# A change to a kernel

A Trainium2 kernel in Tile for eight cores. Each change is traced through the code before it is run; then its result is given, and at the end why.

## The inputs

From the reference program:

~~~python
kernel_name = 'mk_adj_resnorm_d1_adj_r2_368dfd'
_drawn_inputs = setup_float32
def setup_float32(seed: int=0):
    np.random.seed(seed)
    _w = jnp.asarray
    def _rec_inputs():
        import jax
        import jax.numpy as jnp
        _gk = jax.random.key(0)
        x = -0.0005963 + 1.001 * jax.random.normal(jax.random.fold_in(_gk, 1), (2048, 256), jnp.float32)
        _a = jax.random.bernoulli(jax.random.fold_in(_gk, 2), 0.0078125, (2048, 2048))
        _a = jnp.logical_or(_a, jnp.swapaxes(_a, -1, -2))
        _a = jnp.logical_or(_a, jnp.eye(2048, dtype=bool))
        _af = _a.astype(jnp.float32)
        adj = _af
        return (x, adj)
    x, adj = _rec_inputs()
    def _L0_gnn_setup():
        import jax, jax.numpy as jnp
        import numpy as np
        N = 3072
        D_IN = 256
        D_OUT = 256
        DENSITY = 0.005
        key = jax.random.key(0)
        ks = jax.random.split(key, 12)
        x = jax.random.normal(ks[0], (N, D_IN), dtype=jnp.float32)
        adj_a = (jax.random.uniform(ks[1], (N, N)) < DENSITY).astype(jnp.float32)
        adj_b = (jax.random.uniform(ks[2], (N, N)) < DENSITY).astype(jnp.float32)
        W_sa = jax.random.normal(ks[3], (D_IN, D_OUT), dtype=jnp.float32) * (1.414 / np.sqrt(D_IN + D_OUT))
        a_sa = jax.random.normal(ks[4], (1, 2 * D_OUT), dtype=jnp.float32) * (1.414 / np.sqrt(1 + 2 * D_OUT))
        stdv = 1.0 / np.sqrt(D_OUT)
        W_gcnb = jax.random.uniform(ks[5], (D_IN, D_OUT), minval=-stdv, maxval=stdv, dtype=jnp.float32)
        b_gcnb = jax.random.uniform(ks[6], (D_OUT,), minval=-stdv, maxval=stdv, dtype=jnp.float32)
        s = 1.0 / np.sqrt(2 * D_IN)
        Wa = jax.random.uniform(ks[7], (1, 2 * D_IN), minval=-s, maxval=s, dtype=jnp.float32)
        ba = jax.random.uniform(ks[8], (1,), minval=-s, maxval=s, dtype=jnp.float32)
        Wb = jax.random.uniform(ks[9], (1, 2 * D_IN), minval=-s, maxval=s, dtype=jnp.float32)
        bb = jax.random.uniform(ks[10], (1,), minval=-s, maxval=s, dtype=jnp.float32)
        return {'x': x, 'adj_a': adj_a, 'adj_b': adj_b, 'W_sa': W_sa, 'a_sa': a_sa, 'W_gcnb': W_gcnb, 'b_gcnb': b_gcnb, 'Wa': Wa, 'ba': ba, 'Wb': Wb, 'bb': bb}
    _L0_gnn_all = _L0_gnn_setup()
    _L0_gnn_in = {k: v for k, v in _L0_gnn_all.items() if k in ('W_sa', 'a_sa', 'W_gcnb', 'b_gcnb', 'Wa', 'ba', 'Wb', 'bb')}
    del _L0_gnn_all
    return {'x': x, 'adj': adj, 'L0_gnn_W_sa': _L0_gnn_in['W_sa'], 'L0_gnn_a_sa': _L0_gnn_in['a_sa'], 'L0_gnn_W_gcnb': _L0_gnn_in['W_gcnb'], 'L0_gnn_b_gcnb': _L0_gnn_in['b_gcnb'], 'L0_gnn_Wa': _L0_gnn_in['Wa'], 'L0_gnn_ba': _L0_gnn_in['ba'], 'L0_gnn_Wb': _L0_gnn_in['Wb'], 'L0_gnn_bb': _L0_gnn_in['bb']}
def setup_float32(seed=0):
    import zlib
    import numpy as np
    out = dict(_drawn_inputs(seed))
    spreads = {}
    factors = {'L0_gnn_a_sa': 5.401, 'L0_gnn_b_gcnb': 8.0, 'L0_gnn_Wa': 4.394}
    for name, (base, spread) in spreads.items():
        noise = np.random.default_rng([zlib.crc32(name.encode()), seed]).standard_normal(out[name].shape)
        drawn = base * np.exp(spread * noise) if base else spread * noise
        out[name] = jnp.asarray(drawn.astype(out[name].dtype))
    for name, factor in factors.items():
        out[name] = (out[name] * factor).astype(out[name].dtype)
    return out
def setup_inputs():
    return {k: jnp.asarray(v).astype(jnp.bfloat16) for k, v in setup_float32(0).items()}
~~~

## The kernel

This version passes the check below.

~~~python
import math
import concourse.bass as bass
import concourse.tile as tile
from concourse import mybir
from concourse.libnrt import ArmIdentity
from concourse.masks import make_identity
from concourse.replica_groups import get_dma_mask_from_physical, logical_to_physical_core_id
BF = mybir.dt.bfloat16
F32 = mybir.dt.float32
ACT = mybir.ActivationFunctionType
ALU = mybir.AluOpType
AX = mybir.AxisListType
P = 128
N = 2048
D = 256
R = 256
NT = N // P
NODE = 128
NWARM = 10
def input_shard_spec():
    return {"adj": (("core_a", "core_b", "hbm"), None)}
def kernel(tc, ins, outs):
    nc = tc.nc
    x, adj = ins["x"], ins["adj"]
    W_sa, a_sa = ins["L0_gnn_W_sa"], ins["L0_gnn_a_sa"]
    W_g, b_g = ins["L0_gnn_W_gcnb"], ins["L0_gnn_b_gcnb"]
    Wa, ba, Wb, bb = (ins["L0_gnn_" + k] for k in ("Wa", "ba", "Wb", "bb"))
    out = outs[0]
    PE, V, S, G = nc.tensor, nc.vector, nc.scalar, nc.gpsimd
    def mm(o, l, r, start=False, stop=False):
        PE.matmul(o, lhsT=l, rhs=r, start=start, stop=stop, skip_group_check=True)
    with (
        tc.sbuf_pool(name="sb", bufs=1) as sb,
        tc.psum_pool(name="ps", bufs=1) as ps,
        tc.manual_schedule(),
    ):
        wsa = sb.tile([P, 2, D], BF, name="wsa")
        acol = sb.tile([P, 4], BF, name="acol")
        arow = sb.tile([1, 2 * D], BF, name="arow")
        xown = sb.tile([P, 2, D], BF, name="xown")
        x_sb = sb.tile([P, NT, D], BF, name="x_sb")
        adj_sb = sb.tile([P, 2, N], BF, name="adj_sb")
        wgx = sb.tile([P, 2, D + 2], BF, name="wgx")
        brow = sb.tile([P, D + 2], BF, name="brow")
        wc = sb.tile([P, 2, 4], BF, name="wc")
        wcol = sb.tile([P, 2, 4], BF, name="wcol")
        slp = sb.tile([P, 2, 2], BF, name="slp")
        ident = sb.tile([P, P], BF, name="ident")
        ones = sb.tile([P, R], BF, name="ones")
        mhalf = sb.tile([P, 2], F32, name="mhalf")
        lneps = sb.tile([P, 1], F32, name="lneps")
        every = [sb.tile([P, 7, D], BF, name=f"every{t}") for t in range(2)]
        mine = [sb.tile([P, D], BF, name=f"mine{t}") for t in range(2)]
        st = sb.tile([P, 2, 9], F32, name="st")
        junk = sb.tile([P, 1], F32, name="junk")
        junk2 = sb.tile([P, 1], F32, name="junk2")
        sro = sb.tile([P, 2], F32, name="sro")
        srg = sb.tile([P, 8, 2], F32, name="srg")
        dhg = [sb.tile([P, 8, D + 2], BF, name=f"dhg{t}") for t in range(2)]
        def load_x(eng, lo, hi):
            eng.dma_start(out=x_sb[:, lo:hi, :], in_=x[P * lo : P * hi, :].rearrange("(t p) d -> p t d", p=P))
        def load_adj(eng, q):
            eng.dma_start(
                out=adj_sb[:, :, 512 * q : 512 * q + 512],
                in_=adj[:, 512 * q : 512 * q + 512].rearrange("(t p) j -> p t j", t=2),
            )
        nc.sync.dma_start(out=wsa[:], in_=W_sa.rearrange("(c p) d -> p c d", p=P))
        load_adj(nc.sync, 0)
        nc.sync.dma_start(out=arow[:], in_=a_sa[:, :])
        pid = S.partition_id()
        S.dma_start(out=xown[:], in_=x[bass.ds(pid * R, R), :].rearrange("(t p) d -> p t d", t=2))
        load_x(nc.sync, 0, 4)
        load_adj(nc.sync, 1)
        load_adj(nc.sync, 2)
        load_x(nc.sync, 4, 6)
        load_x(nc.sync, 6, 8)
        load_x(nc.sync, 8, 10)
        V.memset(ones[:], 1.0)
        V.memset(brow[:], 0.0)
        make_identity(nc, ident[:])
        G.memset(mhalf[:], -0.5)
        G.memset(lneps[:], math.log(1e-5))
        S.activation(junk[:], lneps[:], ACT.Exp)
        for t in range(2):
            V.memset(every[t][:], 0.0)
        V.memset(st[:, :, 6:8], 0.0)
        V.memset(st[:, :, 8:9], 4e-5 * D)
        pm = ps.tile([P, 512], F32, name="pm")
        psl = ps.tile([P, 512], F32, name="psl")
        pT = ps.tile([P, 2, R], F32, name="pT")
        pz = [ps.tile([P, 512], F32, name=f"pz{t}") for t in range(2)]
        def tr_tile(dt, name):
            return ps.tile([P, 1024 if dt == BF else 512], dt, name=name, tag="tr", bufs=3)
        adjT = sb.tile([P, NT, R], BF, name="adjT")
        e1 = sb.tile([P, NT, R], BF, name="e1")
        dm = sb.tile([P, NT, R], BF, name="dm")
        e2 = sb.tile([P, NT, R], BF, name="e2")
        down = sb.tile([P, 2], F32, name="down")
        dho = [sb.tile([P, D + 2], BF, name=f"dho{t}") for t in range(2)]
        xTo = sb.tile([P, 2, R], BF, name="xTo")
        eps = sb.tile([P, 2], F32, name="eps")
        wsaT = sb.tile([P, 2, D], BF, name="wsaT")
        Tb = sb.tile([P, 2, R], BF, name="Tb")
        gate = sb.tile([P, 2, 2], F32, name="gate")
        v1 = sb.tile([P, 2, D], F32, name="v1")
        iga = sb.tile([P, 2], F32, name="iga")
        rs = sb.tile([P, 2], F32, name="rs")
        x2 = sb.tile([P, 2, D], BF, name="x2")
        mv = sb.tile([P, 2, 2], F32, name="mv")
        rstd = sb.tile([P, 2], F32, name="rstd")
        z = [sb.tile([P, D], F32, name=f"z{t}") for t in range(2)]
        th = [sb.tile([P, D], BF, name=f"th{t}") for t in range(2)]
        y = [sb.tile([P, D], BF, name=f"y{t}") for t in range(2)]
        pas = {}
        def warm(n):
            for _ in range(n):
                mm(pz[1][:, 0:R], ones[:, 0:P], ones[:], start=True, stop=True)
        def nsr(j):
            return srg[:, j // 2, j % 2 : j % 2 + 1]
        def adj_transposes(q, lo=0, hi=4, into=None):
            dst = tr_tile(BF, f"pa{q}")[:] if into is None else into
            for u in range(lo, hi):
                pas[4 * q + u] = dst
                j = 4 * q + u
                for t in range(2):
                    PE.transpose(
                        dst[:, u * R + t * P : u * R + t * P + P], adj_sb[:, t, j * P : j * P + P], ident[:]
                    )
        def adj_evac(q, copy, lo=0, hi=4):
            copy(adjT[:, 4 * q + lo : 4 * q + hi, :].rearrange("p t i -> p (t i)"), pas[4 * q + lo][:, R * lo : R * hi])
        def t_mms(q, lo=0, hi=4):
            for j in range(4 * q + lo, 4 * q + hi):
                for c in range(2):
                    mm(pT[:, c, :], x_sb[:, j, c * P : c * P + P], adjT[:, j, :],
                       start=j == 0 and c == 0, stop=j == NT - 1)
        def p_mms(t, par, k, qs=range(4)):
            lo, hi, dst = parts[t][k]
            n = hi - lo + (hi == D)
            for j in (4 * q + 2 * u + par for q in qs for u in range(2)):
                mm(dst[:, 0:n], e2[:, j, t * P : t * P + P], dhg[par][:, j // 2, lo : lo + n],
                   start=j == 0, stop=j == NT - 1)
        def exps(par, qs):
            for j in (4 * q + 2 * u + par for q in qs for u in range(2)):
                S.activation(e1[:, j, :], psl[:, 0:R], ACT.Exp, bias=nsr(j))
        def masks(q):
            js = slice(4 * q, 4 * q + 4)
            V.tensor_scalar(dm[:, js, :], adjT[:, js, :], 0.0, None, op0=ALU.not_equal)
        def mins(par, q, lo=0, hi=R):
            w = (slice(None), slice(4 * q + par, 4 * q + 4, 2), slice(lo, hi))
            V.tensor_tensor(e2[w], e1[w], dm[w], op=ALU.min)
        def own_rows(t):
            if t == 0:
                S.activation(dho[t][:, 0:D], pz[t][:, 0:D], ACT.Copy, scale=down[:, t : t + 1])
            else:
                V.tensor_scalar(dho[t][:, 0:D], pz[t][:, 0:D], down[:, t : t + 1], None, op0=ALU.mult)
            G.tensor_copy(dho[t][:, D : D + 2], down[:, t : t + 1].to_broadcast([P, 2]))
        def spread(t):
            return cc.remote_dma_broadcast_einops(
                dhg[t][:], dho[t][:], remote_sem=cc.sems[1 + t], repeat="R p f -> S p R f"
            )
        with tc.collective(replica_groups=[list(range(8))], shared_outs=[srg[:], dhg[0][:], dhg[1][:]], sems=3) as cc:
            warm(NWARM)
            ptw = tr_tile(BF, "ptw")
            for dc in range(2):
                for kc in range(2):
                    PE.transpose(
                        ptw[:, dc * D + kc * P : dc * D + kc * P + P], wsa[:, kc, dc * P : dc * P + P], ident[:]
                    )
            V.tensor_copy(wsaT[:].rearrange("p a b -> p (a b)"), ptw[:, 0:512])
            adj_transposes(0, 0, 2)
            pac = pm[:, 8:12]
            for c in range(4):
                mm(pac[:, c : c + 1], arow[:, P * c : P * c + P], ones[0:1, 0:1], start=c == 0, stop=True)
            V.tensor_copy(acol[:], pac)
            adj_evac(0, S.copy, 0, 2)
            pxo = [tr_tile(BF, "pxo"), pz[0][:].bitcast(BF)]
            for kc in range(2):
                for t in range(2):
                    PE.transpose(pxo[kc][:, t * P : t * P + P], xown[:, t, kc * P : kc * P + P], ident[:])
            pw = pm[:, 16:20].rearrange("p (k s) -> p k s", k=2)
            for kc in range(2):
                for dc in range(2):
                    mm(pw[:, kc, :], wsaT[:, dc, kc * P : kc * P + P],
                       acol[:].rearrange("p (s c) -> p c s", s=2)[:, dc, :],
                       start=kc == 0 and dc == 0, stop=dc == 1)
            V.tensor_copy(xTo[:, 0, :], pxo[0][:, 0:R])
            V.tensor_scalar(wcol[:, :, 0:2], pw, -0.99, None, op0=ALU.mult)
            V.tensor_copy(xTo[:, 1, :], pxo[1][:, 0:R])
            V.scalar_tensor_tensor(
                wcol[:, :, 2:4], in0=pw, scalar=-0.99, in1=wcol[:, :, 0:2], op0=ALU.mult, op1=ALU.subtract
            )
            V.tensor_scalar(x2[:], xown[:], 2.0, None, op0=ALU.mult)
            V.memset(x_sb[:, 10, 0:1], 0.0)
            adj_transposes(0, 2, 4, into=tr_tile(BF, "pa0b")[:])
            adj_evac(0, S.copy, 2, 4)
            t_mms(0, 0, 1)
            psc = pm[:, 32:36].rearrange("p (t s) -> p t s", t=2)
            for t in range(2):
                for k, (kc, v) in enumerate(((0, 0), (1, 0), (0, 2), (1, 2))):
                    mm(psc[:, t, :], xTo[:, kc, t * P : t * P + P], wcol[:, kc, v : v + 2],
                       start=t == 0 and k == 0, stop=k == 3)
            V.tensor_copy(sro[:], psc[:, :, 1])
            t_mms(0, 1, 2)
            inc = cc.remote_dma_broadcast_einops(srg[:], sro[:], remote_sem=cc.sems[0], repeat="R p f -> S p R f")
            load_x(nc.sync, 10, 12)
            load_adj(nc.sync, 3)
            load_x(nc.sync, 12, 16)
            with nc.allow_non_contiguous_dma(reason="small columns"):
                for g, w in enumerate((Wa, Wb)):
                    nc.sync.dma_start(out=wc[:, g, :], in_=w.rearrange("o (c p) -> p (o c)", p=P))
            for c in range(2):
                nc.sync.dma_start(out=wgx[:, c, 0:D], in_=W_g[c * P : c * P + P, :])
            nc.sync.dma_start(out=brow[0:1, 0:D], in_=b_g.rearrange("(o d) -> o d", o=1))
            for o, src in enumerate((ba, bb)):
                nc.sync.dma_start(out=brow[0:1, D + o : D + o + 1], in_=src.rearrange("(o d) -> o d", o=1))
            V.tensor_copy(slp[:, :, 0], psc[:, :, 0])
            V.tensor_tensor(slp[:, :, 1], psc[:, :, 0], slp[:, :, 0], op=ALU.subtract)
            S.activation(down[:], psc[:, :, 1], ACT.Exp, scale=0.01 / 0.99)
            S.activation(eps[:], psc[:, :, 0], ACT.Exp, bias=lneps[:], scale=-0.01 / 0.99)
            for t in range(2):
                for kc in range(2):
                    mm(pz[t][:, 0:D], xTo[:, kc, t * P : t * P + P], wsa[:, kc, :], start=kc == 0, stop=kc == 1)
            own_rows(0)
            masks(0)
            own_rows(1)
            inc0 = spread(0)
            pa1 = tr_tile(BF, "pa1")[:]
            adj_transposes(1, 0, 2, into=pa1)
            for t in range(2):
                for v in range(2):
                    mm(psl[:, t * P : t * P + P], slp[:, t, v : v + 1].to_broadcast([P, P]), ident[:],
                       start=t == 0 and v == 0, stop=v == 1)
            adj_transposes(1, 2, 4, into=pa1)
            adj_evac(1, V.tensor_copy, 0, 2)
            adj_evac(1, V.tensor_copy, 2, 4)
            cc.wait_inc(cc.sems[0], inc, acquire=[srg[:]])
            exps(0, range(4))
            adj_transposes(2)
            adj_evac(2, V.tensor_copy)
            G.tensor_copy(junk[:], e1[:, 12, 0:1])
            incs = [inc0, spread(1)]
            G.tensor_copy(wgx[:, :, D : D + 2], wc[:, :, 0:2].rearrange("p g c -> p c g"))
            for t in range(2):
                cc.wait_inc(cc.sems[1 + t], incs[t], acquire=[dhg[t][:]])
        with tc.collective(replica_groups=[list(range(8))], shared_outs=[every[0][:], every[1][:]], sems=3) as cc:
            t_mms(0, 2, 4)
            t_mms(1)
            adj_transposes(3)
            t_mms(2)
            masks(1)
            mins(0, 0)
            mins(0, 1)
            adj_evac(3, V.tensor_copy)
            t_mms(3)
            masks(2)
            masks(3)
            mins(0, 2)
            mins(0, 3)
            exps(1, range(4))
            V.tensor_copy(Tb[:].rearrange("p a b -> p (a b)"), pT[:].rearrange("p a b -> p (a b)"))
            for q in range(2):
                mins(1, q)
            for q in range(2, 4):
                mins(1, q, 0, P)
            parts = [
                [(128, 256, pz[0]), (0, 128, pm)],
                [(192, 256, pz[1]), (64, 192, tr_tile(F32, "pl")), (0, 64, psl)],
            ]
            sums = [dst[:, hi - lo : hi - lo + 1] for lo, hi, dst in (parts[0][0], parts[1][0])]
            pv = [tr_tile(F32, f"pv{t}") for t in range(2)]
            def value_bias(t):
                mm(pv[t][:, 0 : D + 2], ones[:, 0:P], brow[:], start=True)
                for c in range(2):
                    mm(pv[t][:, D : D + 2], xTo[:, c, t * P : t * P + P], wc[:, :, 2 + c])
            def gate_mms(t):
                for c in range(2):
                    mm(pv[t][:, D : D + 2], Tb[:, c, t * P : t * P + P], wgx[:, c, D : D + 2], stop=c == 1)
            def value_mms(t):
                n = D if t else D + 2
                for c in range(2):
                    mm(pv[t][:, 0:n], Tb[:, c, t * P : t * P + P], wgx[:, c, 0:n], stop=c == 1)
            def gates():
                for t in range(2):
                    S.activation(gate[:, t, :], pv[t][:, D : D + 2], ACT.Tanh, scale=0.5)
                G.tensor_scalar(gate[:], gate[:], 1.0, 1e-20, op0=ALU.add, op1=ALU.max)
            def value_scale(t):
                S.activation(v1[:, t, :], pv[t][:, 0:D], ACT.Copy, scale=gate[:, t, 1:2])
            for q in range(4):
                if q == 3:
                    for t in range(2):
                        value_bias(t)
                    gate_mms(1)
                    value_mms(0)
                    gates()
                    value_scale(0)
                for k in range(2):
                    p_mms(0, 0, k, (q,))
            for k in range(2):
                p_mms(0, 1, k)
            value_mms(1)
            def seen(t):
                V.tensor_copy(junk2[:], v1[:, t, 0:1])
            def gate_inv():
                V.reciprocal(iga[:], gate[:, :, 0])
            def row_scale(t):
                V.scalar_tensor_tensor(
                    rs[:, t : t + 1], in0=sums[t], scalar=eps[:, t : t + 1], in1=iga[:, t : t + 1],
                    op0=ALU.add, op1=ALU.mult,
                )
            def row_inv(t):
                V.reciprocal(rs[:, t : t + 1], rs[:, t : t + 1])
            def gated(t, k):
                lo, hi, src = parts[t][k]
                V.scalar_tensor_tensor(
                    z[t][:, lo:hi], in0=src[:, 0 : hi - lo], scalar=rs[:, t : t + 1], in1=v1[:, t, lo:hi],
                    op0=ALU.mult, op1=ALU.add,
                )
                S.activation(th[t][:, lo:hi], z[t][:, lo:hi], ACT.Tanh, scale=0.25)
            def norm_y(t):
                V.tensor_tensor(y[t][:], th[t][:], x2[:, t, :], op=ALU.add)
            def norm_aggr(t):
                V.bn_aggr(mv[:, t, :], st[:, t, :])
                if t == 0:
                    G.tensor_tensor(rstd[:, 0:1], mv[:, 0, 1:2], mhalf[:, 0:1], op=ALU.pow)
                else:
                    S.activation(rstd[:, 1:2], mv[:, 1, 1:2], ACT.Abs_reciprocal_sqrt)
            def norm_out(t):
                V.tensor_scalar(
                    mine[t][:], y[t][:], mv[:, t, 0:1], rstd[:, t : t + 1], op0=ALU.subtract, op1=ALU.mult
                )
            def send(t):
                for arm in tc.SwitchCoreId([mybir.EngineType.Pool], n=NODE):
                    rank = arm.logical % 8
                    base = arm.logical - rank
                    if rank == 0:
                        if t == 0:
                            cc.wait_entry_barrier(synchronizes=[every[0][:], every[1][:]])
                        incs = 0
                        for r in range(1, 8):
                            m = get_dma_mask_from_physical(logical_to_physical_core_id(base + r), arm.pa.phys)
                            incs += m.bit_count()
                        cc.wait_inc(cc.sems[t], incs, acquire=[every[t][:]])
                    else:
                        dst = ArmIdentity(logical_to_physical_core_id(base), n=NODE)
                        m = get_dma_mask_from_physical(arm.pa.phys, dst.pa.phys)
                        cc.remote_dma(
                            every[t][:, rank - 1, :], mine[t][:], remote_sem=cc.sems[t], local_sem=cc.sems[2],
                            pid=dst.pa.pnc, routing_id=dst.pa.rid, dma_engine_mask=m,
                        )
            def sends_done():
                for arm in tc.SwitchCoreId([mybir.EngineType.Pool], n=NODE):
                    rank = arm.logical % 8
                    if rank:
                        dst = logical_to_physical_core_id(arm.logical - rank)
                        m = get_dma_mask_from_physical(arm.pa.phys, dst)
                        cc.wait_inc(cc.sems[2], 2 * m.bit_count(), acquire_for_writing=[mine[0][:], mine[1][:]])
            for src in (sro, dho[0], dho[1]):
                G.memset(src[:, 0:1], 0.0)
            mins(1, 2, P, R)
            mins(1, 3, P, R)
            gate_inv()
            for k in range(3):
                for par in range(2):
                    p_mms(1, par, k)
            row_scale(0)
            row_inv(0)
            seen(0)
            gated(0, 0)
            gated(0, 1)
            value_scale(1)
            row_scale(1)
            norm_y(0)
            row_inv(1)
            V.bn_stats(st[:, 0, 0:6], y[0][:])
            gated(1, 0)
            norm_aggr(0)
            gated(1, 1)
            gated(1, 2)
            norm_out(0)
            send(0)
            norm_y(1)
            V.bn_stats(st[:, 1, 0:6], y[1][:])
            norm_aggr(1)
            norm_out(1)
            send(1)
            sent = G.memset(junk[:], 0.0)
            sends_done()
        oview = out.rearrange("(r t p) d -> t p r d", t=2, p=P)
        for t in range(2):
            nc.sync.dma_start(out=oview[t, :, 0, :], in_=mine[t][:])
        stores = [nc.sync.dma_start(out=oview[t, :, 1:8, :], in_=every[t][:]) for t in range(2)]
        tc.add_manual_dep(stores[0].ins, sent.ins.name,
            mybir.DependencyInfo(mybir.DependencyClass.Sync, mybir.DependencyReason.DATA), reason="sends first")
~~~

## The check

Each version is built for the chip and then run in the instruction-level simulator with its race detector on. The run must end, and the outputs must be finite and agree with the reference within bounds. A version can fail by a data race, a semaphore race, a deadlock, NaN or inf, wrong values, a read of memory that it has not written, or a refusal by the build. The simulator fills memory that was never written with NaN and refuses most reads of bytes that still belong to an earlier tile. Tile gives a tile its slot at its first write; tiles of one tag take their slots in the order in which the code first writes them, while other ready work may be reordered; a deadlock over slots is found when the kernel is built.

## Change 1, to the kernel above

~~~diff
--- before.py
+++ after.py
@@ -41,7 +41,9 @@
         x_sb = sb.tile([P, NT, D], BF, name="x_sb")
         adj_sb = sb.tile([P, 2, N], BF, name="adj_sb")
         wgx = sb.tile([P, 2, D + 2], BF, name="wgx")
-        brow = sb.tile([P, D + 2], BF, name="brow")
+        brow = sb.tile([P, 2], BF, name="brow")
+        bbc = sb.tile([P, D], BF, name="bbc")
+        wrow = sb.tile([8, P], BF, name="wrow")
         wc = sb.tile([P, 2, 4], BF, name="wc")
         wcol = sb.tile([P, 2, 4], BF, name="wcol")
         slp = sb.tile([P, 2, 2], BF, name="slp")
@@ -75,6 +77,8 @@
         load_x(nc.sync, 4, 6)
         load_x(nc.sync, 6, 8)
         load_x(nc.sync, 8, 10)
+        for g, w in enumerate((Wa, Wb)):
+            nc.sync.dma_start(out=wrow[4 * g : 4 * g + 4, :], in_=w.rearrange("o (c p) -> (o c) p", p=P))
         V.memset(ones[:], 1.0)
         V.memset(brow[:], 0.0)
         make_identity(nc, ident[:])
@@ -204,15 +208,12 @@
             inc = cc.remote_dma_broadcast_einops(srg[:], sro[:], remote_sem=cc.sems[0], repeat="R p f -> S p R f")
             load_x(nc.sync, 10, 12)
             load_adj(nc.sync, 3)
+            nc.sync.dma_start(out=bbc[:], in_=b_g.rearrange("(o d) -> o d", o=1).to_broadcast([P, D]))
             load_x(nc.sync, 12, 16)
-            with nc.allow_non_contiguous_dma(reason="small columns"):
-                for g, w in enumerate((Wa, Wb)):
-                    nc.sync.dma_start(out=wc[:, g, :], in_=w.rearrange("o (c p) -> p (o c)", p=P))
             for c in range(2):
                 nc.sync.dma_start(out=wgx[:, c, 0:D], in_=W_g[c * P : c * P + P, :])
-            nc.sync.dma_start(out=brow[0:1, 0:D], in_=b_g.rearrange("(o d) -> o d", o=1))
             for o, src in enumerate((ba, bb)):
-                nc.sync.dma_start(out=brow[0:1, D + o : D + o + 1], in_=src.rearrange("(o d) -> o d", o=1))
+                nc.sync.dma_start(out=brow[0:1, o : o + 1], in_=src.rearrange("(o d) -> o d", o=1))
             V.tensor_copy(slp[:, :, 0], psc[:, :, 0])
             V.tensor_tensor(slp[:, :, 1], psc[:, :, 0], slp[:, :, 0], op=ALU.subtract)
             S.activation(down[:], psc[:, :, 1], ACT.Exp, scale=0.01 / 0.99)
@@ -245,12 +246,18 @@
         with tc.collective(replica_groups=[list(range(8))], shared_outs=[every[0][:], every[1][:]], sems=3) as cc:
             t_mms(0, 2, 4)
             t_mms(1)
+            pwc = pm[:].bitcast(BF)[:, 0:8]
+            PE.transpose(pwc, wrow[:], ident[0:8, 0:8])
             adj_transposes(3)
             t_mms(2)
             masks(1)
             mins(0, 0)
             mins(0, 1)
-            adj_evac(3, V.tensor_copy)
+            V.tensor_copy(wc[:].rearrange("p g c -> p (g c)"), pwc)
+            pv = [tr_tile(F32, "pv0"), tr_tile(F32, "pv1")]
+            V.tensor_copy(pv[1][:, 0:D], bbc[:])
+            for lo in (0, 2):
+                adj_evac(3, V.tensor_copy, lo, lo + 2)
             t_mms(3)
             masks(2)
             masks(3)
@@ -267,37 +274,39 @@
                 [(192, 256, pz[1]), (64, 192, tr_tile(F32, "pl")), (0, 64, psl)],
             ]
             sums = [dst[:, hi - lo : hi - lo + 1] for lo, hi, dst in (parts[0][0], parts[1][0])]
-            pv = [tr_tile(F32, f"pv{t}") for t in range(2)]
-            def value_bias(t):
-                mm(pv[t][:, 0 : D + 2], ones[:, 0:P], brow[:], start=True)
-                for c in range(2):
-                    mm(pv[t][:, D : D + 2], xTo[:, c, t * P : t * P + P], wc[:, :, 2 + c])
+            def value_bias():
+                mm(pv[0][:, 0:D], ident[:], bbc[:], start=True)
+                for t in range(2):
+                    cols = pv[0][:, D + 2 * t : D + 2 * t + 2]
+                    mm(cols, ones[:, 0:P], brow[:])
+                    for c in range(2):
+                        mm(cols, xTo[:, c, t * P : t * P + P], wc[:, :, 2 + c])
             def gate_mms(t):
                 for c in range(2):
-                    mm(pv[t][:, D : D + 2], Tb[:, c, t * P : t * P + P], wgx[:, c, D : D + 2], stop=c == 1)
+                    mm(pv[0][:, D + 2 * t : D + 2 * t + 2], Tb[:, c, t * P : t * P + P], wgx[:, c, D : D + 2])
             def value_mms(t):
                 n = D if t else D + 2
                 for c in range(2):
                     mm(pv[t][:, 0:n], Tb[:, c, t * P : t * P + P], wgx[:, c, 0:n], stop=c == 1)
             def gates():
-                for t in range(2):
-                    S.activation(gate[:, t, :], pv[t][:, D : D + 2], ACT.Tanh, scale=0.5)
+                S.activation(
+                    gate[:].rearrange("p t g -> p (t g)"), pv[0][:, D : D + 4], ACT.Tanh, scale=0.5
+                )
                 G.tensor_scalar(gate[:], gate[:], 1.0, 1e-20, op0=ALU.add, op1=ALU.max)
             def value_scale(t):
                 S.activation(v1[:, t, :], pv[t][:, 0:D], ACT.Copy, scale=gate[:, t, 1:2])
             for q in range(4):
-                if q == 3:
-                    for t in range(2):
-                        value_bias(t)
-                    gate_mms(1)
-                    value_mms(0)
-                    gates()
-                    value_scale(0)
                 for k in range(2):
                     p_mms(0, 0, k, (q,))
+            value_bias()
+            gate_mms(1)
+            value_mms(0)
+            gates()
+            value_mms(1)
+            for t in range(2):
+                value_scale(t)
             for k in range(2):
                 p_mms(0, 1, k)
-            value_mms(1)
             def seen(t):
                 V.tensor_copy(junk2[:], v1[:, t, 0:1])
             def gate_inv():
@@ -367,7 +376,6 @@
             seen(0)
             gated(0, 0)
             gated(0, 1)
-            value_scale(1)
             row_scale(1)
             norm_y(0)
             row_inv(1)
~~~

### Trace

1. The diff in order:
 - `brow` shrinks to [128, 2]. New SBUF tiles are `bbc` [128, 256] BF and `wrow` [8, 128] BF.
 - Two early loads of Wa and Wb go into `wrow`, on the sync queue.
 - A broadcast load of b_g goes into `bbc`. The two column loads into `wc` and the b_g load into `brow` are removed, and ba and bb now go to `brow[0:1, o]`.
 - In the second collective, `PE.transpose(pwc, wrow[:], ident[0:8, 0:8])` targets PSUM tile `pm`.
 - `V.tensor_copy(wc..., pwc)` is added, `pv` is created earlier under tag "tr", and `V.tensor_copy(pv[1][:, 0:D], bbc[:])` is added. `adj_evac(3)` is split in two.
 - `value_bias`, `gate_mms` and `gates` use `pv[0][:, 256:260]` for all four gate columns.
 - The value work moves after the q loop, and both `value_scale` calls move up.

2. `wrow` loads. For g=0, rows 0..3 take Wa; for g=1, rows 4..7 take Wb. Each w is (1, 512), so `(o c) p` gives 4 rows of 128 and the shapes agree. Row 4g+c, element p, is w_g[128c+p], the value that the old `wc[p, g, c]` held. Every byte of `wrow` is written before the transpose reads it.

3. The transpose. Its input is [8, 128], its identity 8x8, and its output [128, 8] in BF inside `pm`. Column 4g+c maps to `wc[:, g, c]` under `p g c -> p (g c)`. Could it destroy something live in `pm`? The earlier contents there are `pac`, `pw` and `psc`. Their readers, the last being `S.activation(eps[:], psc[:, :, 0], ...)`, precede it in the code, so Tile orders the write after them. The next user is `p_mms(0, 0, 1)`, whose j=0 matmul has start=True and comes after the copy out. This place is clean.

4. Who writes `wc` before each read? The old writer was the pair of DMAs `nc.sync.dma_start(out=wc[:, g, :], ...)` in the first collective, and both are removed. The only writer left is `V.tensor_copy(wc[:].rearrange("p g c -> p (g c)"), pwc)` in the second collective, after `mins(0, 1)`. There are two readers. `value_bias` reads `wc[:, :, 2 + c]` later in the code, which is satisfied. The other reader lies between two hunks and is unchanged:
 `G.tensor_copy(wgx[:, :, D : D + 2], wc[:, :, 0:2].rearrange("p g c -> p c g"))`
 It stands near the end of the first collective, just after `incs = [inc0, spread(1)]`.

5. Could that read be moved behind the new write? Dependencies follow program order, and the kernel runs under `tc.manual_schedule()`. The GpSimd copy precedes the VectorE copy in the code, so the edge between them is write-after-read: the new write waits for the old read, not the reverse. No other line fills `wc`; there is no memset of it. `wc` has its own name in a bufs=1 pool, so no earlier tile filled those bytes on its behalf. The copy therefore reads 4 BF elements per partition that no instruction has written, on every core and every schedule.

6. What follows if the read is let through? `wgx[:, :, 256:258]` has no other writer: the W_g DMAs fill `0:D` only. The values there would be NaN. `gate_mms(1)` and `value_mms(0)`, whose n is 258, multiply them into the gate columns. The unwritten read itself comes first.

7. Slots of tag "tr". First writes run ptw, pa0, pxo, pa0b, pa1, pa2, pa3, then pv1 (the VectorE copy), pv0 (`value_bias`), pl (`p_mms(1, ...)`). With three slots, pv1 follows pa1's release, pv0 follows pa2's, and pl follows pa3's. pa1 and pa2 are evacuated in the first collective, and pa3 by `adj_evac(3)` right after the pv1 write. Does the pv1 copy, sitting ahead of `adj_evac(3)` on VectorE, wait for pa3? It does not, because pa1's slot is free by then. No cycle appears.

8. The seed in pv1. `value_mms(1)` has no start, so it adds only where written-bits are set. Which matmul set them in that bank? Only BF transposes used the "tr" slots before. The Trainium skill's PSUM page says that VectorE writes neither set nor clear the bits, and that a 2-byte transpose clears the bank's bits and was not seen to set them on its own outputs. On that account the first c=0 matmul overwrites the bias seed, and rows with t=1 lose b_g, which is scaled by 8. This is a second fault, of wrong finite values, and it lies later than step 5.

9. pv0. `mm(pv[0][:, 0:D], ident[:], bbc[:], start=True)` clears the whole bank's bits, then columns 256..259 are overwritten by their first matmul and accumulated after that. For t=0 the cols are 256:258 and `value_mms(0)` covers 0:258; for t=1 they are 258:260 through `gate_mms(1)`. `gates` reads 256:260 into (t, g) order, which is right. `brow` is zero except in row 0, and `ones` sums over the rows, so the sum gives ba and bb.

10. `bbc` is a partition-broadcast source read of 256 elements. The DMA page of the Trainium skill allows a source to repeat. Its writer precedes both readers.

11. Weighing. Step 5 is met on every schedule and stands earliest in program order: the GpSimd copy of `wc` in the first collective has lost its producer. The overwritten seed of step 8 would surface only in values, after that. The forecast is a stop on a read of memory never written, with NaN as the alternative appearance of the same fault.

Verdict before the run: it reads memory that it has not written, or goes out of bounds (chance of passing: 2 in 100).

### Result

The version read memory that it had not written, or went out of bounds.

~~~text
concourse.bass_interp.WorkerFailure: Worker process crashed during simulation: 1 (exit code 1), 2 (exit code 1), 3 (exit code 1), 4 (exit code 1), 5 (exit code 1), 6 (exit code 1), 8 (exit code 1)
Worker 1 raised RuntimeError: Attempt to read data for sbuf tensor wc_112 (id: 16) accessed memory that's uninitialized
(The other workers' errors are in this exception's `raised`, and on stderr.)
~~~

## Trying a fix

Steps 4 and 5 found it: the uninitialized read of `wc_112` reported by worker 1 is the GpSimd copy into `wgx`. That copy must follow the new fill of `wc`. Step 8's seed in `pv[1]` also needs a TensorE write with start, so both are mended.

~~~diff
--- before.py
+++ after.py
@@ -241,5 +241,4 @@
             G.tensor_copy(junk[:], e1[:, 12, 0:1])
             incs = [inc0, spread(1)]
-            G.tensor_copy(wgx[:, :, D : D + 2], wc[:, :, 0:2].rearrange("p g c -> p c g"))
             for t in range(2):
                 cc.wait_inc(cc.sems[1 + t], incs[t], acquire=[dhg[t][:]])
@@ -255,6 +254,7 @@
             mins(0, 1)
             V.tensor_copy(wc[:].rearrange("p g c -> p (g c)"), pwc)
+            G.tensor_copy(wgx[:, :, D : D + 2], wc[:, :, 0:2].rearrange("p g c -> p c g"))
             pv = [tr_tile(F32, "pv0"), tr_tile(F32, "pv1")]
-            V.tensor_copy(pv[1][:, 0:D], bbc[:])
+            mm(pv[1][:, 0:D], ident[:], bbc[:], start=True)
             for lo in (0, 2):
                 adj_evac(3, V.tensor_copy, lo, lo + 2)
~~~

`wc` is now filled before GpSimd reads it, and `wgx` is complete before `gate_mms(1)`. The identity matmul places b_g in `pv[1]` and sets the written-bits, so `value_mms(1)` adds. The tag "tr" keeps its first-write order, and `pv1` waits only for `pa1`, already evacuated. No tile is added. The remaining risk is a fault in the later, so far unreached code, such as the shared gate columns. Chance of passing: 87 in 100.

The patched version passed the check.

The pass confirms the reordered `wgx` copy, which cures the unwritten read; the patched version was not run on a chip. The moved copy and the new seed ran together, so it does not prove that the `pv[1]` line was needed. That line moves the seed from VectorE to TensorE, giving up that part of the change. "`pv1` waits only for `pa1`" is true of the slot; the matmul also waits for `bbc`'s load. By the code, seeding in `value_bias` would also do; that is not run.

## Why change 1 failed

The rule against a read of memory that the version has not written comes from the check; that the read here comes before the new write follows from program order. Before the change, the two DMAs into `wc`, earlier in the first collective, protected the GpSimd copy. By the code a chip would be harmed too: the gate columns would be built from whatever bytes lay in SBUF. That is not run.

The trace in hindsight. The forecast was right, by the real cause; steps 4 and 5 decided it.

Step 1 is false in "both `value_scale` calls move up": `value_scale(0)` moves down, from before the q=3 matmuls to after the loop; `value_scale(1)` moves up.

Step 8's lost seed did not show in these two runs: the failing version stopped before it, and the patched version seeds through TensorE. On a chip the doubt stays open for the VectorE seed: the PSUM page of the Trainium skill reports that a 2-byte transpose clears the bits and did not set them on its outputs, so the seed would likely be overwritten; not run.

Step 6's NaN path is not run.

To carry over. When a change moves a buffer's only producer later, list every reader of that buffer, those on unchanged lines between the hunks included, and check that each still follows the new write in program order.
